# A change to a kernel

A Trainium2 kernel in raw Bass. Each change is traced through the code before it is run; then its result is given, and at the end why.

## The inputs

The reference program's inputs, by name, type and shape:

~~~text
L0_attn_x: float32 [16, 512, 128]
L0_attn_W_kv: float32 [128, 32]
L0_attn_g_kv: float32 [32]
L0_attn_W_kdec: float32 [32, 128]
L0_attn_W_vdec: float32 [32, 128]
L0_attn_W_q: float32 [128, 64]
L0_attn_W_qdec: float32 [64, 128]
L0_attn_W_krope: float32 [128, 512]
L0_attn_W_qrope: float32 [64, 512]
L0_attn_W_o: float32 [128, 128]
L0_ffn_router_w: float32 [16, 128]
L0_ffn_correction_bias: float32 [16]
L0_ffn_gate_w: float32 [16, 128, 32]
L0_ffn_up_w: float32 [16, 128, 32]
L0_ffn_down_w: float32 [16, 32, 128]
L0_ffn_shared_gate_w: float32 [256, 128]
L0_ffn_shared_up_w: float32 [256, 128]
L0_ffn_shared_down_w: float32 [128, 256]
~~~

## The kernel

This version passes the check below. Parts that the changes do not touch are left out, as marked.

~~~python
import concourse.bass as bass
from concourse import mybir
from contextlib import ExitStack
B, T, C = 16, 512, 128
NH, HD, RD = 16, 8, 32
FD = HD + RD
QR, KR = 64, 32
E, NG, HE = 16, 4, 32
EG = E // NG
TOPG, TOPK = 2, 4
HS = 256
P = 128
NT = T // P
RMS_EPS, LN_EPS = 1e-6, 1e-5
BH = P // FD
FR = BH * FD
SLOTS = (2 * NH + BH - 1) // BH * BH
FB = SLOTS // BH
HG = 4
GROUPS = NH // HG
PAIRS = NH // 2
SCALE = 1.0 / float(FD) ** 0.5
HIDDEN = -1e30
SLOT = 32
VW = HD + 1
PS = 5
MAX_STEPS = (((0, 3, 0),), ((0, 2, 0), (0, 0, 384)), ((1, 3, 0),), ((1, 2, 0), (1, 0, 384)),
             ((0, 1, 0), (1, 1, 256)))
EXP_STEPS = (((0, 0, 0),), ((0, 1, 0), (0, 3, 384)), ((1, 0, 0),), ((1, 1, 0), (1, 3, 384)),
             ((0, 2, 0), (1, 2, 256)))
SB = PS * PAIRS
HALVES = 2
CHUNKS = 6
AHEAD = 13
def steady_steps():
    at = [[] for _ in range(SB)]
    def put(step, *item):
        at[step].append(item)
    put(0, "load_x", 1, 0, 0)
    put(0, "load_residual", -1, 0, 0)
    for n in range(CHUNKS):
        put(n // 2, "stack", 0, 1, n)
        put(22 + n, "stack", 1, 0, n)
    put(1, "turn_x", 1, 0, 0)
    put(2, "latents", 1, 0, 0)
    put(5, "values", 0, 0, 0)
    for t, (k, q, c, f) in enumerate(((3, 4, 5, (7, 8, 9)), (6, 8, 9, (12, 13, 14)),
                                      (10, 11, 14, (16, 17, 18)), (15, 16, 17, (19, 20, 21)))):
        put(k, "k_rope", 1, t, 0)
        put(q, "q_rope", 1, t, 0)
        put(c, "contents", 1, t, 0)
        for n in range(3):
            put(f[n], "features", 1, t, n)
    for g in range(GROUPS):
        put((10 * g + 13) % SB, "pv", 0 if 10 * g + 13 < SB else -1, g, 0)
        put((10 * g + 15) % SB, "turn", 0 if 10 * g + 15 < SB else -1, g, 0)
        put((10 * g - 3) % SB, "rows", 0 if g else 1, g, 0)
    put(6, "turn_heads", -1, 0, 0)
    put(7, "project_out", -1, 0, 0)
    put(9, "x1", -1, 0, 0)
    put(11, "turn_x1", -1, 0, 0)
    put(12, "logits", -1, 0, 0)
    for n in range(7):
        put(21 + 2 * n, "route", -1, n, 0)
    steps = []
    for n in range(SB):
        m = n + AHEAD
        steps.append(("max", m // SB, m % SB // PS, m % PS))
        steps += at[n]
        steps.append(("exp", 0, n // PS, n % PS))
    return steps
STEADY = steady_steps()
ITEMS = {phase: [item for item in STEADY if item[1] in batches] for phase, batches in
         (("before", (1,)), ("first", (0, 1)), ("steady", (-1, 0, 1)), ("last", (-1, 0)), ("after", (-1,)))}
SCRATCH = ("turn_x", "latents", "k_rope", "q_rope", "contents", "features", "turn_heads",
           "project_out", "turn_x1", "logits")
SCRATCH_BANKS = (2, 3)
def scratch_uses(b, phase):
    def uses(p):
        return [item for item in ITEMS[p] if item[0] in SCRATCH]
    n0, n1, n2, n3 = (len(uses(p)) // 2 for p in ("before", "first", "steady", "last"))
    start = {"before": 0, "first": n0, "steady": n2 * (b - 1) + (n0 + n1), "last": n0 + n1 + n2 * (B - 2),
             "after": n0 + n1 + n2 * (B - 2) + n3}[phase]
    return {item: (n % 2, start + (n // 2 + 1)) for n, item in enumerate(uses(phase))}
def slots_of(n, i, half):
    heads = [h for h in range(NH * half // HALVES, NH * (half + 1) // HALVES) if (n * NH + h) % BH == i]
    return heads[0], heads[-1] + 1, (n * NH + heads[0]) // BH, (n * NH + heads[-1]) // BH + 1
STACKED = 16 * CHUNKS * BH
FE = E * HE
FH = FE + HS
HB = FH // P
ROUTED = FE // P
def chunk_items():
    items = []
    for n, block in enumerate([*range(ROUTED, HB), *range(ROUTED)]):
        items.append(("hidden", n, block))
        if n >= HB - NT:
            items.append(("down", n - (HB - NT), 0))
        if n == 3:
            items.append(("split", 0, 0))
    items += [("weights", 0, 0), ("norm", 0, 0)]
    return items
CHUNK_ITEMS = chunk_items()
def count_of(c):
    return c // 2 + 1
def after(engine, semaphore, value):
    if not isinstance(value, int) or value > 0:
        engine.wait_ge(semaphore, value)
def mla_moe_kernel(nc, x, w_qkv, w_kvdec, g_kv, w_qdec, w_krope, w_qrope, w_o, router, bias,
                   gate, up, down, sgate, sup, sdown, cos, sin, out, x1_dram, x1t_dram, cw_dram):
    f32, f32r, bf16 = mybir.dt.float32, mybir.dt.float32r, mybir.dt.bfloat16
    ALU, ACT, AX = mybir.AluOpType, mybir.ActivationFunctionType, mybir.AxisListType
    ctx = ExitStack()
    def sb(name, shape, dt=f32):
        return ctx.enter_context(nc.sbuf_tensor(name, shape, dt))
    def sem(name):
        return ctx.enter_context(nc.semaphore(name))
    with ctx:
# ... lines 119 to 133 left out
        lower = sb("lower", [P, E, E])
# ... lines 135 to 150 left out
        va = sb("va", [P, NT, NH * VW + SLOT - VW])
        probs = sb("probs", [P, 2, 2 * PS, T])
        nm = sb("nm", [P, 2, NT, HG])
        rows = sb("rows", [HG, 1, 2, T], f32r)
        ot = sb("ot", [P, T])
        rs = sb("rs", [P, NT, HG])
        on = sb("on", [P, NT, NH, HD])
# ... lines 158 to 166 left out
        sbias = sb("sbias", [P, NT, E])
        t2 = sb("t2", [P, 8, NT * NG])
        gmask = sb("gmask", [P, NT, NG])
        masked = sb("masked", [P, NT, E])
        above = sb("above", [P, E, E])
        equal = sb("equal", [P, E, E])
        rank = sb("rank", [P, NT, E])
# ... lines 174 to 176 left out
        psum = ctx.enter_context(nc.psum_tensor("psum", [P, 8, T], f32))
# ... lines 178 to 180 left out
        CONSTS = 9
# ... lines 182 to 194 left out
        s_mxr = sem("maxima_taken")
        s_nmt = sem("maxima_transposed")
        s_mh = sem("max_hi_ready")
        s_ml = sem("max_lo_ready")
# ... lines 199 to 201 left out
        s_msk = sem("future_zeroed")
        s_pv = sem("values_weighted")
        s_oc = sem("weighted_copied")
        s_otr = sem("weighted_transposed")
        s_rs = sem("inverse_sums_ready")
        s_on = sem("heads_normalised")
        s_var = sem("variance_ready")
        s_rstd = sem("rstd_ready")
        s_x1 = sem("x1_ready")
        s_cw = sem("expert_weights_ready")
        s_kept = sem("x1_stored")
        s_keptt = sem("x1t_stored")
        s_keptw = sem("expert_weights_stored")
        s_dve = sem("dve_chain")
        arena = probs[:, :, :, :].rearrange("p a s t -> p (a s t)")
        taken = [0]
        def view(size):
            taken[0] += size
            return arena[:, taken[0] - size:taken[0]]
# ... lines 221 to 261 left out
        def _(sp):
            for dst, src in ((wqkv[:, :], w_qkv), (wkvd[QR:QR + KR, 0:2 * P], w_kvdec), (gkv[QR:QR + KR, :], g_kv),
# ... lines 264 to 267 left out
                             (sin_sb[:, :, :], sin.rearrange("(n p) d -> p n d", p=P))):
                sp.dma_start(dst, src).then_inc(s_w, 16)
            def attend(b, phase):
                use = scratch_uses(b, phase)
                for item in ITEMS[phase]:
                    kind, d, u, k = item
                    c = b + d
                    if kind == "load_x":
                        after(sp, s_qct, c)
                        sp.dma_start(xn[:, :, :], x[c].rearrange("(n p) d -> p n d", p=P)).then_inc(s_x, 16)
                    elif kind == "load_residual":
                        after(sp, s_x1, NT * c)
                        sp.dma_start(xr[:, :, :], x[c].rearrange("(n p) d -> p n d", p=P)).then_inc(s_xr, 16)
                    elif kind == "stack":
                        if k == 0:
                            if u == 0:
                                n, made = use[("features", 1, NT - 1, 2)]
                                after(sp, s_read[n], made)
                            after(sp, s_exp, SB * c - (SB // 2 if u == 0 else 0))
                        n, part = k // 3, k % 3
                        stack, source = ((ks, (hi, lo, hi)), (qs, (hi, hi, lo)))[n]
                        for i in range(BH):
                            h0, h1, f0, f1 = slots_of(n, i, u)
                            sp.dma_start(stack[part * FD:part * FD + FD, h0:h1:BH, :].bitcast(f32),
                                         source[part][i * FD:i * FD + FD, f0:f1, :].bitcast(f32)).then_inc(s_stk[u], 16)
                    elif kind == "rows":
                        after(sp, s_mh, GROUPS * c + u + 1)
                        after(sp, s_ml, GROUPS * c + u + 1)
                        for n in range(2):
                            sp.dma_start(qs[3 * FD + n:3 * FD + n + 1, HG * u:HG * u + HG, :].bitcast(f32),
                                         rows[:, 0, n, :].bitcast(f32)).then_inc(s_row[u], 16)
                    elif kind == "turn_x1":
                        after(sp, s_x1, NT * c + NT)
                        sp.dma_start(x1_dram[c].rearrange("(n p) d -> p n d", p=P), x1[:, :, :]).then_inc(s_kept, 16)
                    elif kind == "logits":
                        n, made = use[("turn_x1", -1, 0, 0)]
                        after(sp, s_read[n], made)
                        sp.dma_start(x1t_dram[c], x1t[:, :]).then_inc(s_keptt, 16)
                    elif kind == "route" and u == 6:
                        after(sp, s_cw, c + 1)
                        sp.dma_start(cw_dram[c], cw[:, :, :].rearrange("p n e -> p (n e)")).then_inc(s_keptw, 16)
# ... lines 309 to 317 left out
            sp.wait_ge(s_keptw, 16 * B)
            sp.wait_ge(s_pv, GROUPS * B)
            for dst, src in ((w_in[:, 0, :], gate), (w_in[:, 1, :], up), (w_in[:, 2, 0:HS], sgate), (w_in[:, 2, HS:], sup),
                             (wdn[:, 0:FE].rearrange("p (k c) -> p k c", c=C), down.rearrange("(k p) c -> p k c", p=P)),
                             (wdn[:, FE:].rearrange("p (k c) -> p k c", c=C), sdown.rearrange("(k p) c -> p k c", p=P))):
                sp.dma_start(dst, src).then_inc(s_we, 16)
            def chunk(c, q):
                if not isinstance(c, int) or c + 1 < B:
                    after(sp, s_u, HB * c)
                    after(sp, s_ct, c)
                    sp.dma_start(xdt[1 - q], x1t_dram[c + 1]).then_inc(s_dxt[1 - q], 16)
                    sp.dma_start(cwd[1 - q].rearrange("p n e -> p (n e)"), cw_dram[c + 1]).then_inc(s_dxt[1 - q], 16)
                    after(sp, s_zd, c)
                    sp.dma_start(xd[1 - q], x1_dram[c + 1].rearrange("(n p) d -> p n d", p=P)).then_inc(s_dx[1 - q], 16)
                if not isinstance(c, int) or c >= 1:
                    after(sp, s_od, NT * c)
                    sp.dma_start(out[c - 1].rearrange("(n p) d -> p n d", p=P), yd[1 - q]).then_inc(s_out[1 - q], 16)
# ... lines 335 to 348 left out
        def _(pool):
            pool.memset(ident[:, :], 0.0).then_inc(s_zero, 1)
            pool.memset(identb[:, :], 0.0).then_inc(s_zero, 1)
            pool.memset(maskb[:, :], 0.0).then_inc(s_zero, 1)
            pool.memset(lower[:, :, :], 0.0).then_inc(s_zero, 1)
            pool.memset(feat[:, :, 2 * NH:, :], 0.0).then_inc(s_zero, 1)
            pool.memset(ones[:, :], 1.0).then_inc(s_const, 1)
# ... lines 356 to 364 left out
            def attend(b, phase):
                use = scratch_uses(b, phase)
                for item in ITEMS[phase]:
                    kind, d, u, k = item
                    c = b + d
                    if kind == "contents":
                        if u == 0:
                            after(pool, s_va, c)
                        after(pool, s_ms, NT * c + u + 1)
                        pool.tensor_tensor(out=rr[:, u:u + 1], in0=ms[:, u:u + 1], in1=mhalf[:, 0:1],
                                           op=ALU.pow).then_inc(s_rr, 1)
                    elif kind in ("k_rope", "q_rope"):
                        n = kind == "q_rope"
                        bank, made = use[item]
                        after(pool, s_read[bank], made)
                        rope = feat[:, u % 2, NH * n:NH * n + NH, HD:]
                        pool.tensor_tensor(out=rope, in0=rope, in1=turned[n][:, :, :], op=ALU.add).then_inc(s_rope, 1)
                    elif kind == "values":
                        after(pool, s_pv, GROUPS * c)
                        after(pool, s_vn, NT * c + NT)
                        pool.tensor_tensor(out=va[:, :, 0:NH * VW].rearrange("p n (h d) -> p n h d", h=NH)[:, :, :, 0:HD],
                                           in0=vn[:, :, :, :], in1=rr[:, :].unsqueeze(2).unsqueeze(3).to_broadcast([P, NT, NH, HD]),
                                           op=ALU.mult).then_inc(s_va, 1)
                    elif kind == "exp" and k == PS - 1:
                        after(pool, s_msk, 3 * (PAIRS * c + u))
                        after(pool, s_exp, PS * (PAIRS * c + u) + PS)
                        pool.tensor_tensor(out=tick[:, 1:2], in0=mhalf[:, 0:1], in1=mhalf[:, 0:1], op=ALU.add)
                        at = probs[:, (u // 2) % 2, :, :]
                        s = PS * (u % 2)
                        for part in (at[:, s:s + 4, 0:P], at[:, s + 1:s + 4:2, 3 * P:4 * P],
                                     at[:, s + 4, :].rearrange("p (a c) -> p a c", a=2)[:, :, 0:P]):
                            pool.affine_select(out=part, in_=part, compare_op=ALU.is_ge, fill=0.0, base=0,
                                               pattern=[[0, part.shape[1]], [1, P]],
                                               channel_multiplier=-1).then_inc(s_msk, 1)
                    elif kind == "x1":
                        after(pool, s_var, c + 1)
                        pool.tensor_tensor(out=rstd[:, :], in0=ve[:, :], in1=mhalf[:, :], op=ALU.pow).then_inc(s_rstd, 1)
            attend(-1, "before")
            attend(0, "first")
            attend(1, "steady")
            with pool.Fori(2, B - 1) as b:
                attend(b, "steady")
            attend(B - 1, "last")
            attend(B, "after")
# ... lines 409 to 416 left out
            def chunk(c, q):
                if not isinstance(c, int) or c >= 1:
                    after(pool, s_vd, c)
                    pool.tensor_tensor(out=rstd[:, :], in0=ve[:, :], in1=mhalf[:, :], op=ALU.pow).then_inc(s_rd, 1)
# ... lines 421 to 432 left out
        def _(act):
            act.wait_ge(s_const, CONSTS)
            def attend(b, phase):
                use = scratch_uses(b, phase)
                for item in ITEMS[phase]:
                    kind, d, u, k = item
                    c = b + d
                    if item in use:
                        n, made = use[item]
                        bank = psum[:, SCRATCH_BANKS[n], :]
                    if kind == "turn_x":
                        after(act, s_made[n], made)
                        act.activation(xt[:, :], bank, ACT.Copy).then_inc(s_read[n], 1)
                    elif kind == "latents":
                        after(act, s_made[n], made)
                        act.activation(qct[:, :], bank[0:QR + KR, :], ACT.Copy).then_inc(s_qct, 1)
                        act.activation(sq[:, :], bank[0:QR + KR, :], ACT.Square).then_inc(s_read[n], 1)
                    elif kind == "contents":
                        after(act, s_va, c)
                        after(act, s_rr, NT * c + u + 1)
                        parts = bank[:, 0:3 * P].rearrange("p (n h d) -> p n h d", n=3, h=NH)
                        act.activation(vn[:, u, :, :], parts[:, 2, :, :], ACT.Copy).then_inc(s_vn, 1)
                        act.activation(feat[:, u % 2, NH:2 * NH, 0:HD], parts[:, 0, :, :], ACT.Copy)
                        act.activation(feat[:, u % 2, 0:NH, 0:HD], parts[:, 1, :, :], ACT.Copy,
                                       scale=rr[:, u:u + 1]).then_inc(s_read[n], 1)
                    elif kind == "features":
                        if u == 0 and k == 0:
                            for half in range(HALVES):
                                after(act, s_stk[half], STACKED * c)
                        after(act, s_made[n], made)
                        f0, f1 = 4 * k, min(4 * k + 4, FB)
                        act.activation(hi[0:FR, f0:f1, u * P:u * P + P],
                                       bank[0:FR, 0:(f1 - f0) * P].rearrange("p (f t) -> p f t", t=P),
                                       ACT.Copy).then_inc(s_hi, 1)
                    elif kind == "exp":
                        m = PS * u + k
                        if m % (2 * PS) == 0:
                            after(act, s_pv, GROUPS * c + u // 2 - 1)
                        after(act, s_st, SB * c + m + 1)
                        act.activation(probs[:, (u // 2) % 2, PS * (u % 2) + k, :], psum[:, 4 + m % 2, :], ACT.Exp,
                                       scale=SCALE).then_inc(s_exp, 1)
                    elif kind == "rows":
                        after(act, s_row[(u - 1) % GROUPS], 32 * c + 32 if u else 32 * c)
                        after(act, s_nmt, GROUPS * c + u + 1)
                        act.activation(rows[:, 0, 0, :], psum[0:HG, 7, :], ACT.Copy).then_inc(s_mh, 1)
                    elif kind == "pv":
                        after(act, s_otr, GROUPS * c + u)
                        after(act, s_pv, GROUPS * c + u + 1)
                        act.activation(ot[:, :], psum[:, 6, :], ACT.Copy).then_inc(s_oc, 1)
                    elif kind == "turn_heads":
                        after(act, s_keptt, 16 * c)
                        after(act, s_made[n], made)
                        act.activation(ont[:, :], bank, ACT.Copy).then_inc(s_read[n], 1)
                    elif kind == "turn_x1":
                        after(act, s_made[n], made)
                        act.activation(x1t[:, :], bank, ACT.Copy).then_inc(s_read[n], 1)
                    elif kind == "logits":
                        after(act, s_cw, c)
                        after(act, s_made[n], made)
                        act.activation(sc[:, :, :], bank[:, 0:NT * E].rearrange("p (n e) -> p n e", n=NT), ACT.Exp,
                                       scale=-1.0).then_inc(s_read[n], 1)
# ... lines 494 to 500 left out
            act.wait_ge(s_we, 16 * 6)
            act.activation(w_hi, w_in, ACT.Copy).then_inc(s_wh, 1)
            act.wait_ge(s_pick, 3)
            act.activation(picks_r, picks, ACT.Copy).then_inc(s_wh, 1)
            def chunk(c, q):
                for kind, n, block in CHUNK_ITEMS:
                    if kind == "split" and (not isinstance(c, int) or c + 1 < B):
                        after(act, s_dxt[1 - q], 32 * count_of(c + 1))
                        after(act, s_u, HB * c)
                        act.activation(x_hi[1 - q], xdt[1 - q], ACT.Copy).then_inc(s_xh, 1)
                    elif kind == "weights" and (not isinstance(c, int) or c + 1 < B):
                        after(act, s_ct, c + 2)
                        act.activation(cw_hi[1 - q], psum[0:E, 4, :], ACT.Copy).then_inc(s_ch, 1)
                    elif kind == "hidden" and (not isinstance(c, int) or 0 <= c < B):
                        after(act, s_hu, HB * c + n - 1)
                        after(act, s_g, HB * c + n + 1)
                        act.activation(act_out[n % 2], psum[:, n % 2, :], ACT.Silu).then_inc(s_act, 1)
            chunk(-1, 1)
            chunk(0, 0)
# ... lines 520 to 526 left out
            chunk(B - 1, 1)
            chunk(B, 0)
        @block.vector
        def _(dve):
            dve.memset(ks[96:P, :, :].bitcast(f32), 1.0).then_inc(s_const, 1)
            dve.memset(va[:, :, :], 1.0).then_inc(s_const, 1)
            dve.wait_ge(s_w, 16 * 11)
            dve.tensor_scalar(wkvg[QR:QR + KR, :], wkvd[QR:QR + KR, 0:2 * P], gkv[QR:QR + KR, 0:1], None,
                              ALU.mult).then_inc(s_const, 1)
            LINKS = 37
            def attend(b, phase):
                use = scratch_uses(b, phase)
                linked = [0]
                def link(ins):
                    linked[0] += 1
                    ins.then_inc(s_dve, 1)
                    after(dve, s_dve, LINKS * (b - 1) + linked[0])
                def ranks(out_, mine, other, gt, eq, low):
                    dve.tensor_tensor(gt, other, mine, ALU.is_gt)
                    link(dve.tensor_tensor(eq, other, mine, ALU.is_equal))
                    link(dve.tensor_tensor(eq, eq, low, ALU.mult))
                    link(dve.tensor_tensor(gt, gt, eq, ALU.add))
                    link(dve.tensor_reduce(out_, gt, AX.X, ALU.add))
                for item in ITEMS[phase]:
                    kind, d, u, k = item
                    c = b + d
                    if item in use:
                        n, made = use[item]
                        bank = psum[:, SCRATCH_BANKS[n], :]
                    if kind in ("k_rope", "q_rope"):
                        which = kind == "q_rope"
                        after(dve, s_rope, 2 * (NT * c + u - 1) + which + 1)
                        after(dve, s_made[n], made)
                        src = bank.rearrange("p (h d) -> p h d", h=NH)
                        H = RD // 2
# ... lines 562 to 567 left out
                    elif kind == "contents":
                        after(dve, s_made[n], made)
                        dve.tensor_scalar(ms[:, u:u + 1], bank[:, 3 * P:3 * P + 1], 1.0 / KR, RMS_EPS,
                                          ALU.mult, ALU.add).then_inc(s_ms, 1)
                    elif kind == "features":
                        after(dve, s_hi, 3 * (NT * c + u) + k + 1)
# ... lines 574 to 576 left out
                                          hi[0:FR, f0:f1, u * P:u * P + P].bitcast(f32), ALU.subtract).then_inc(s_read[n], 1)
                    elif kind == "max":
                        m = PS * u + k
                        g = u // 2
                        if m % (2 * PS) == 0:
                            after(dve, s_nmt, GROUPS * c + g - 1)
                        after(dve, s_mx, SB * c + m + 1)
                        if k == PS - 1:
                            a = dve.tensor_reduce(nm[:, g % 2, 1, 2 * (u % 2):2 * (u % 2) + 2],
                                                  psum[:, m % 2, :].rearrange("p (a c) -> p a c", a=2), AX.X, ALU.max, negate=True)
                        else:
                            for i, qt, c0 in MAX_STEPS[k]:
                                h = 2 * (u % 2) + i
                                a = dve.tensor_reduce(nm[:, g % 2, qt, h:h + 1], psum[:, m % 2, c0:c0 + (qt + 1) * P],
                                                      AX.X, ALU.max, negate=True)
                        a.then_inc(s_mxr, 1)
                    elif kind == "rows":
                        after(dve, s_mh, GROUPS * c + u + 1)
                        dve.tensor_tensor(rows[:, 0, 1, :], psum[0:HG, 7, :], rows[:, 0, 0, :].bitcast(f32),
                                          ALU.subtract).then_inc(s_ml, 1)
                    elif kind == "turn":
                        after(dve, s_otr, GROUPS * c + u + 1)
                        heads = psum[:, 7, :].rearrange("p (n h c) -> p n h c", n=NT, h=HG)
                        dve.reciprocal(rs[:, :, :].unsqueeze(3), heads[:, :, :, HD:HD + 1]).then_inc(s_rs, 1)
                        after(dve, s_rs, GROUPS * c + u + 1)
                        dve.tensor_tensor(on[:, :, HG * u:HG * u + HG, :], heads[:, :, :, 0:HD],
                                          rs[:, :, :].unsqueeze(3).to_broadcast([P, NT, HG, HD]),
                                          ALU.mult).then_inc(s_on, 1)
                    elif kind == "project_out":
                        after(dve, s_xr, 16 * c + 16)
                        after(dve, s_made[n], made)
                        dve.tensor_tensor(z[:, :, :], bank.rearrange("p (n d) -> p n d", n=NT), xr[:, :, :],
                                          ALU.add).then_inc(s_read[n], 1)
                        after(dve, s_read[n], made)
                        for t in range(NT):
# ... lines 612 to 616 left out
                        link(a)
                        dve.tensor_scalar(ve[:, :].unsqueeze(2), mv[:, :, 1:2], LN_EPS, None, ALU.add).then_inc(s_var, 1)
                    elif kind == "x1":
                        after(dve, s_rstd, c + 1)
                        after(dve, s_kept, 16 * c)
                        for t in range(NT):
                            dve.tensor_scalar(x1[:, t, :], z[:, t, :], mv[:, t, 0:1], rstd[:, t:t + 1], ALU.subtract,
                                              ALU.mult).then_inc(s_x1, 1)
                    elif kind == "route" and u == 0:
                        n, made = use[("logits", -1, 0, 0)]
# ... lines 627 to 635 left out
                        dve.tensor_tensor(s1, a0, a1, ALU.min)
                        dve.tensor_tensor(s2, a2, a3, ALU.max)
                        link(dve.tensor_tensor(s3, a2, a3, ALU.min))
                        dve.tensor_tensor(s4, s0, s2, ALU.min)
                        link(dve.tensor_tensor(s5, s1, s3, ALU.max))
                        link(dve.tensor_tensor(s1, s0, s2, ALU.max))
                        link(dve.tensor_tensor(s3, s4, s5, ALU.max))
                        link(dve.tensor_tensor(s0, s1, s3, ALU.add))
                    elif kind == "route" and u == 1:
                        gs = t2[:, 0, :].rearrange("p (n g) -> p n g", n=NT)
                        NG2 = [P, NT, NG, NG]
                        gt, eq = (v[:, 0:NG, :].rearrange("p n (g f) -> p n g f", g=NG) for v in (above, equal))
                        ranks(gmask[:, :, :], gs.unsqueeze(3).to_broadcast(NG2), gs.unsqueeze(2).to_broadcast(NG2),
                              gt, eq, lower[:, 0:NG, 0:NG].unsqueeze(1).to_broadcast(NG2))
                        link(dve.tensor_scalar(gmask[:, :, :], gmask[:, :, :], TOPG - 0.5, -3e38, ALU.is_gt, ALU.mult))
                        link(dve.tensor_tensor(masked[:, :, :].rearrange("p n (g e) -> p (n g) e", g=NG),
                                               sbias[:, :, :].rearrange("p n (g e) -> p (n g) e", g=NG),
                                               gmask[:, :, :].rearrange("p n g -> p (n g)").unsqueeze(2).to_broadcast([P, NT * NG, EG]),
                                               ALU.add))
                    elif kind == "route" and u < 6:
                        v = masked[:, u - 2, :]
                        ranks(rank[:, u - 2, :], v.unsqueeze(2).to_broadcast([P, E, E]), v.unsqueeze(1).to_broadcast([P, E, E]),
                              above[:, :, :], equal[:, :, :], lower[:, :, :])
                    elif kind == "route":
                        link(dve.tensor_scalar(rank[:, :, :], rank[:, :, :], TOPK - 0.5, None, ALU.is_lt))
                        link(dve.tensor_tensor(rank[:, :, :], rank[:, :, :], sc[:, :, :], ALU.mult))
                        link(dve.tensor_reduce(wsum[:, 0, :], rank[:, :, :], AX.X, ALU.add))
                        link(dve.tensor_scalar(wsum[:, 0, :], wsum[:, 0, :], 1e-20, None, ALU.add))
                        link(dve.reciprocal(wsum[:, 1, :], wsum[:, 0, :]))
                        after(dve, s_keptw, 16 * c)
                        dve.tensor_tensor(cw[:, :, :], rank[:, :, :], wsum[:, 1, :].unsqueeze(2).to_broadcast([P, NT, E]),
                                          ALU.mult).then_inc(s_cw, 1)
                assert linked[0] in (0, LINKS)
            attend(-1, "before")
            attend(0, "first")
# ... lines 671 to 677 left out
            DLINKS = 2
            def chunk(c, q):
                def link(ins, n):
                    ins.then_inc(s_dvd, 1)
                    after(dve, s_dvd, DLINKS * (c - 1) + n)
                for kind, n, block in CHUNK_ITEMS:
# ... lines 684 to 690 left out
                    elif kind == "hidden" and (not isinstance(c, int) or 0 <= c < B):
                        after(dve, s_act, HB * c + n + 1)
                        after(dve, s_u, HB * c + n + 1)
                        h = hid[q][block]
                        dve.tensor_tensor(h, psum[:, 2 + n % 2, :], act_out[n % 2], ALU.mult).then_inc(s_hu, 1)
                        if block < ROUTED:
                            after(dve, s_hu, HB * c + n + 1)
                            after(dve, s_cb, ROUTED * c + block + 1)
                            dve.tensor_tensor(h, psum[:, 4 + block % 2, :], h, ALU.mult).then_inc(s_hid, 1)
                    elif kind == "norm" and (not isinstance(c, int) or c >= 1):
                        after(dve, s_dx[1 - q], 16 * count_of(c - 1))
                        after(dve, s_dn, NT * c)
                        dve.tensor_tensor(zd[1 - q], psum[:, 6 + 1 - q, :].rearrange("p (n d) -> p n d", n=NT), xd[1 - q],
                                          ALU.add).then_inc(s_zd, 1)
                        after(dve, s_zd, c)
                        for t in range(NT):
# ... lines 707 to 711 left out
                        link(a, 2)
                        dve.tensor_scalar(ve[:, :].unsqueeze(2), mv[:, :, 1:2], LN_EPS, None, ALU.add).then_inc(s_vd, 1)
                        after(dve, s_out[1 - q], 16 * (count_of(c - 1) - 1))
                        after(dve, s_rd, c)
                        for t in range(NT):
                            dve.tensor_scalar(yd[1 - q][:, t, :], zd[1 - q][:, t, :], mv[:, t, 0:1], rstd[:, t:t + 1],
                                              ALU.subtract, ALU.mult).then_inc(s_od, 1)
            chunk(-1, 1)
            chunk(0, 0)
# ... lines 721 to 730 left out
        def _(pe):
            pe.wait_ge(s_w, 16 * 11)
            pe.wait_ge(s_const, CONSTS)
            def attend(b, phase):
                use = scratch_uses(b, phase)
                def wait_use(item):
                    after(pe, s_read[use[item][0]], use[item][1])
                for item in ITEMS[phase]:
# ... lines 739 to 750 left out
                    elif kind == "latents":
                        wait_use(("turn_x", d, 0, 0))
                        pe.matmul(bank[0:QR + KR, :], wqkv[:, :], xt[:, :], start=True, stop=True).then_inc(s_made[n], 1)
                    elif kind == "k_rope":
                        pe.matmul(bank, xt[:, at], wkr[:, :], start=True, stop=True).then_inc(s_made[n], 1)
                    elif kind == "q_rope":
                        if u == 0:
                            wait_use(("latents", d, 0, 0))
                        pe.matmul(bank, qct[0:QR, at], wqr[:, :], start=True, stop=True).then_inc(s_made[n], 1)
                    elif kind == "contents":
                        pe.matmul(bank[:, 0:P], qct[0:QR, at], wqd[:, :], start=True, stop=True)
                        pe.matmul(bank[:, P:3 * P], qct[QR:QR + KR, at], wkvg[QR:QR + KR, :], start=True, stop=True)
                        pe.matmul(bank[:, 3 * P:3 * P + 1], sq[QR:QR + KR, at], ones[QR:QR + KR, :],
                                  start=True, stop=True).then_inc(s_made[n], 1)
                    elif kind == "features":
                        if k == 0:
# ... lines 767 to 769 left out
                        for f in range(4 * k, min(4 * k + 4, FB)):
                            a = pe.transpose(bank[0:FR, (f - 4 * k) * P:(f - 4 * k) * P + P],
                                             tile[:, f * FR:f * FR + FR], ident[:, :])
                        a.then_inc(s_made[n], 1)
                    elif kind == "max":
                        m = PS * u + k
                        if m % (SB // HALVES) == 0:
                            half = m // (SB // HALVES)
                            after(pe, s_stk[half], STACKED * c + STACKED)
                        after(pe, s_mxr, SB * c + m - 1)
                        for i, qt, c0 in MAX_STEPS[k]:
                            w = (qt + 1) * P
                            dst = psum[:, m % 2, c0:c0 + w]
                            pe.matmul(dst, qs[0:3 * FD, 2 * u + i, qt * P:qt * P + P],
                                      ks[0:3 * FD, 2 * u + i, 0:w], start=True, stop=False)
                            a = pe.matmul(dst[:, w - P:w], identb[:, :], maskb[:, :], start=False, stop=True)
                        a.then_inc(s_mx, 1)
                    elif kind == "rows":
                        after(pe, s_mxr, SB * c + 2 * PS * (u + 1))
                        after(pe, s_ml, GROUPS * c + u)
                        after(pe, s_on, GROUPS * c + u - 1)
                        for qt in range(NT):
                            a = pe.matmul(psum[0:HG, 7, qt * P:qt * P + P], nm[:, u % 2, qt, :], ident[:, :],
                                          start=True, stop=True)
                        a.then_inc(s_nmt, 1)
                    elif kind == "exp":
                        m = PS * u + k
                        if m % (2 * PS) == 0:
                            after(pe, s_row[u // 2], 32 * c + 32)
                        after(pe, s_exp, SB * c + m - 1)
                        for i, kt, c0 in EXP_STEPS[k]:
                            h = 2 * u + i
                            w = T - kt * P
                            a = pe.matmul(psum[:, 4 + m % 2, c0:c0 + w], ks[0:3 * FD + 2, h, kt * P:kt * P + P],
                                          qs[0:3 * FD + 2, h, kt * P:T], start=True, stop=True)
                        a.then_inc(s_st, 1)
                    elif kind == "pv":
                        if u == 0:
                            after(pe, s_va, c + 1)
                        after(pe, s_msk, 6 * (GROUPS * c + u) + 6)
                        after(pe, s_oc, GROUPS * c + u)
                        for kt in range(NT):
                            for j in range(HG):
                                i, s = j % 2, PS * (j // 2)
                                slot, c0 = ((s + 4, 2 * P * i) if kt == 2 else
                                            (s + 2 * i + (kt > 0), 3 * P if kt == 3 else 0))
                                w = T - kt * P
                                h = HG * u + j
                                a = pe.matmul(psum[SLOT * j:SLOT * j + SLOT, 6, kt * P:T], va[:, kt, h * VW:h * VW + SLOT],
                                              probs[:, u % 2, slot, c0:c0 + w], start=kt == 0, stop=kt == NT - 1)
                        a.then_inc(s_pv, 1)
                    elif kind == "turn":
                        after(pe, s_oc, GROUPS * c + u + 1)
                        after(pe, s_ml, GROUPS * c + u + 2 if phase != "after" else GROUPS * B)
                        after(pe, s_on, GROUPS * c + u)
                        for qt in range(NT):
                            a = pe.transpose(psum[:, 7, qt * P:qt * P + P], ot[:, qt * P:qt * P + P], ident[:, :])
                        a.then_inc(s_otr, 1)
                    elif kind == "turn_heads":
                        after(pe, s_on, GROUPS * c + GROUPS)
                        for t in range(NT):
                            a = pe.transpose(bank[:, t * P:t * P + P], on[:, t, :, :].rearrange("p h d -> p (h d)"), ident[:, :])
                        a.then_inc(s_made[n], 1)
                    elif kind == "project_out":
# ... lines 834 to 842 left out
                    elif kind == "logits":
                        wait_use(("turn_x1", d, 0, 0))
                        for t in range(NT):
                            a = pe.matmul(bank[:, t * E:t * E + E], x1t[:, t * P:t * P + P], rw[:, :], start=True, stop=True)
# ... lines 847 to 853 left out
            attend(B, "after")
            pe.wait_ge(s_mxr, SB * B)
            pe.wait_ge(s_exp, SB * B)
            pe.wait_ge(s_on, GROUPS * B)
            pe.wait_ge(s_cw, B)
            pe.wait_ge(s_we, 16 * 6)
            pe.wait_ge(s_wl, 1)
            pe.wait_ge(s_wh, 2)
            def split_product(dst, cols, q):
                which, at = cols // T, slice(cols % T, cols % T + P)
                pe.matmul(dst, w_hi[:, which, at], x_hi[q], start=True, stop=False)
                pe.matmul(dst, w_hi[:, which, at], x_lo[q], start=False, stop=False)
                return pe.matmul(dst, w_lo[:, which, at], x_hi[q], start=False, stop=True)
            def chunk(c, q):
                for kind, n, block in CHUNK_ITEMS:
# ... lines 869 to 874 left out
                    elif kind == "hidden" and (not isinstance(c, int) or 0 <= c < B):
# ... lines 876 to 879 left out
                        after(pe, s_act, HB * c + n - 1)
                        split_product(psum[:, n % 2, :], at, q).then_inc(s_g, 1)
                        after(pe, s_hu, HB * c + n - 1)
                        split_product(psum[:, 2 + n % 2, :], at + step, q).then_inc(s_u, 1)
                        if block < ROUTED:
                            if block == 0:
# ... lines 886 to 889 left out
                            pe.matmul(dst, picks_r[:, cols], cw_hi[q], start=True, stop=False)
                            pe.matmul(dst, picks_r[:, cols], cw_lo[q], start=False, stop=True).then_inc(s_cb, 1)
                    elif kind == "down" and (not isinstance(c, int) or c >= 1):
                        if n == 0:
# ... lines 894 to 911 left out
def kernel(**inputs):
# ... lines 913 to 945 left out
    for name, v in arrays.items():
        sent["in_" + name] = _np.ascontiguousarray(v)
        args.append(nc.dram_tensor("in_" + name, v.shape, f32, kind="ExternalInput").ap())
    args.append(nc.dram_tensor("out_0", (B, T, C), f32, kind="ExternalOutput").ap())
    args.append(nc.dram_tensor("x1_kept", (B, T, C), f32, kind="Internal").ap())
    args.append(nc.dram_tensor("x1t_kept", (B, C, T), f32, kind="Internal").ap())
    args.append(nc.dram_tensor("weights_kept", (B, P, NT * E), f32, kind="Internal").ap())
# ... lines 953 to 956 left out
~~~

## The check

Each version is built for the chip and then run in the instruction-level simulator with its race detector on. The run must end, and the outputs must be finite and agree with the reference within bounds. A version can fail by a data race, a semaphore race, a deadlock, NaN or inf, wrong values, a read of memory that it has not written, or a refusal by the build. The simulator fills memory that was never written with NaN and refuses most reads of bytes that still belong to an earlier tile.

## Change 1, to the kernel above

~~~diff
--- before.py
+++ after.py
@@ -40,12 +40,12 @@
     put(0, "load_residual", -1, 0, 0)
     for n in range(CHUNKS):
         put(n // 2, "stack", 0, 1, n)
-        put(22 + n, "stack", 1, 0, n)
+        put(20 + n // 2, "stack", 1, 0, n)
     put(1, "turn_x", 1, 0, 0)
     put(2, "latents", 1, 0, 0)
     put(5, "values", 0, 0, 0)
-    for t, (k, q, c, f) in enumerate(((3, 4, 5, (7, 8, 9)), (6, 8, 9, (12, 13, 14)),
-                                      (10, 11, 14, (16, 17, 18)), (15, 16, 17, (19, 20, 21)))):
+    for t, (k, q, c, f) in enumerate(((3, 4, 4, (8, 9, 9)), (5, 6, 7, (11, 12, 13)),
+                                      (10, 11, 12, (14, 15, 16)), (13, 14, 15, (17, 18, 19)))):
         put(k, "k_rope", 1, t, 0)
         put(q, "q_rope", 1, t, 0)
         put(c, "contents", 1, t, 0)
@@ -58,10 +58,10 @@
     put(6, "turn_heads", -1, 0, 0)
     put(7, "project_out", -1, 0, 0)
     put(9, "x1", -1, 0, 0)
-    put(11, "turn_x1", -1, 0, 0)
-    put(12, "logits", -1, 0, 0)
+    put(20, "turn_x1", -1, 0, 0)
+    put(21, "logits", -1, 0, 0)
     for n in range(7):
-        put(21 + 2 * n, "route", -1, n, 0)
+        put(24 + 2 * n, "route", -1, n, 0)
     steps = []
     for n in range(SB):
         m = n + AHEAD
@@ -82,6 +82,8 @@
     start = {"before": 0, "first": n0, "steady": n2 * (b - 1) + (n0 + n1), "last": n0 + n1 + n2 * (B - 2),
              "after": n0 + n1 + n2 * (B - 2) + n3}[phase]
     return {item: (n % 2, start + (n // 2 + 1)) for n, item in enumerate(uses(phase))}
+MAX_BANKS = (0, 1, 6)
+MAX_FREE = {m % 3: m + 1 - SB for m in range(SB - 3, SB)}
 def slots_of(n, i, half):
     heads = [h for h in range(NH * half // HALVES, NH * (half + 1) // HALVES) if (n * NH + h) % BH == i]
     return heads[0], heads[-1] + 1, (n * NH + heads[0]) // BH, (n * NH + heads[-1]) // BH + 1
@@ -208,6 +210,10 @@
         s_var = sem("variance_ready")
         s_rstd = sem("rstd_ready")
         s_x1 = sem("x1_ready")
+        s_pool = sem("pool_chain")
+        s_above = sem("rank_terms_ready")
+        s_rank = sem("ranks_ready")
+        s_masked = sem("groups_masked")
         s_cw = sem("expert_weights_ready")
         s_kept = sem("x1_stored")
         s_keptt = sem("x1t_stored")
@@ -396,6 +402,20 @@
                             pool.affine_select(out=part, in_=part, compare_op=ALU.is_ge, fill=0.0, base=0,
                                                pattern=[[0, part.shape[1]], [1, P]],
                                                channel_multiplier=-1).then_inc(s_msk, 1)
+                    elif kind == "route" and 2 <= u < 6:
+                        n = NT * c + u - 2
+                        v = masked[:, u - 2, :]
+                        mine, other = v.unsqueeze(2).to_broadcast([P, E, E]), v.unsqueeze(1).to_broadcast([P, E, E])
+                        after(pool, s_masked, c + 1)
+                        after(pool, s_rank, n)
+                        pool.tensor_tensor(out=above[:, :, :], in0=other, in1=mine, op=ALU.is_gt)
+                        pool.tensor_tensor(out=equal[:, :, :], in0=other, in1=mine, op=ALU.is_equal).then_inc(s_pool, 1)
+                        after(pool, s_pool, 2 * n + 1)
+                        pool.tensor_tensor(out=equal[:, :, :], in0=equal[:, :, :], in1=lower[:, :, :],
+                                           op=ALU.mult).then_inc(s_pool, 1)
+                        after(pool, s_pool, 2 * n + 2)
+                        pool.tensor_tensor(out=above[:, :, :], in0=above[:, :, :], in1=equal[:, :, :],
+                                           op=ALU.add).then_inc(s_above, 1)
                     elif kind == "x1":
                         after(pool, s_var, c + 1)
                         pool.tensor_tensor(out=rstd[:, :], in0=ve[:, :], in1=mhalf[:, :], op=ALU.pow).then_inc(s_rstd, 1)
@@ -478,7 +498,7 @@
                     elif kind == "pv":
                         after(act, s_otr, GROUPS * c + u)
                         after(act, s_pv, GROUPS * c + u + 1)
-                        act.activation(ot[:, :], psum[:, 6, :], ACT.Copy).then_inc(s_oc, 1)
+                        act.activation(ot[:, :], psum[:, 7, :], ACT.Copy).then_inc(s_oc, 1)
                     elif kind == "turn_heads":
                         after(act, s_keptt, 16 * c)
                         after(act, s_made[n], made)
@@ -533,7 +553,7 @@
             dve.wait_ge(s_w, 16 * 11)
             dve.tensor_scalar(wkvg[QR:QR + KR, :], wkvd[QR:QR + KR, 0:2 * P], gkv[QR:QR + KR, 0:1], None,
                               ALU.mult).then_inc(s_const, 1)
-            LINKS = 37
+            LINKS = 20
             def attend(b, phase):
                 use = scratch_uses(b, phase)
                 linked = [0]
@@ -541,12 +561,6 @@
                     linked[0] += 1
                     ins.then_inc(s_dve, 1)
                     after(dve, s_dve, LINKS * (b - 1) + linked[0])
-                def ranks(out_, mine, other, gt, eq, low):
-                    dve.tensor_tensor(gt, other, mine, ALU.is_gt)
-                    link(dve.tensor_tensor(eq, other, mine, ALU.is_equal))
-                    link(dve.tensor_tensor(eq, eq, low, ALU.mult))
-                    link(dve.tensor_tensor(gt, gt, eq, ALU.add))
-                    link(dve.tensor_reduce(out_, gt, AX.X, ALU.add))
                 for item in ITEMS[phase]:
                     kind, d, u, k = item
                     c = b + d
@@ -583,11 +597,11 @@
                         after(dve, s_mx, SB * c + m + 1)
                         if k == PS - 1:
                             a = dve.tensor_reduce(nm[:, g % 2, 1, 2 * (u % 2):2 * (u % 2) + 2],
-                                                  psum[:, m % 2, :].rearrange("p (a c) -> p a c", a=2), AX.X, ALU.max, negate=True)
+                                                  psum[:, MAX_BANKS[m % 3], :].rearrange("p (a c) -> p a c", a=2), AX.X, ALU.max, negate=True)
                         else:
                             for i, qt, c0 in MAX_STEPS[k]:
                                 h = 2 * (u % 2) + i
-                                a = dve.tensor_reduce(nm[:, g % 2, qt, h:h + 1], psum[:, m % 2, c0:c0 + (qt + 1) * P],
+                                a = dve.tensor_reduce(nm[:, g % 2, qt, h:h + 1], psum[:, MAX_BANKS[m % 3], c0:c0 + (qt + 1) * P],
                                                       AX.X, ALU.max, negate=True)
                         a.then_inc(s_mxr, 1)
                     elif kind == "rows":
@@ -645,18 +659,24 @@
                         gs = t2[:, 0, :].rearrange("p (n g) -> p n g", n=NT)
                         NG2 = [P, NT, NG, NG]
                         gt, eq = (v[:, 0:NG, :].rearrange("p n (g f) -> p n g f", g=NG) for v in (above, equal))
-                        ranks(gmask[:, :, :], gs.unsqueeze(3).to_broadcast(NG2), gs.unsqueeze(2).to_broadcast(NG2),
-                              gt, eq, lower[:, 0:NG, 0:NG].unsqueeze(1).to_broadcast(NG2))
+                        mine, other = gs.unsqueeze(3).to_broadcast(NG2), gs.unsqueeze(2).to_broadcast(NG2)
+                        after(dve, s_rank, NT * c)
+                        dve.tensor_tensor(gt, other, mine, ALU.is_gt)
+                        link(dve.tensor_tensor(eq, other, mine, ALU.is_equal))
+                        link(dve.tensor_tensor(eq, eq, lower[:, 0:NG, 0:NG].unsqueeze(1).to_broadcast(NG2), ALU.mult))
+                        link(dve.tensor_tensor(gt, gt, eq, ALU.add))
+                        link(dve.tensor_reduce(gmask[:, :, :], gt, AX.X, ALU.add))
                         link(dve.tensor_scalar(gmask[:, :, :], gmask[:, :, :], TOPG - 0.5, -3e38, ALU.is_gt, ALU.mult))
-                        link(dve.tensor_tensor(masked[:, :, :].rearrange("p n (g e) -> p (n g) e", g=NG),
-                                               sbias[:, :, :].rearrange("p n (g e) -> p (n g) e", g=NG),
-                                               gmask[:, :, :].rearrange("p n g -> p (n g)").unsqueeze(2).to_broadcast([P, NT * NG, EG]),
-                                               ALU.add))
-                    elif kind == "route" and u < 6:
-                        v = masked[:, u - 2, :]
-                        ranks(rank[:, u - 2, :], v.unsqueeze(2).to_broadcast([P, E, E]), v.unsqueeze(1).to_broadcast([P, E, E]),
-                              above[:, :, :], equal[:, :, :], lower[:, :, :])
-                    elif kind == "route":
+                        dve.tensor_tensor(masked[:, :, :].rearrange("p n (g e) -> p (n g) e", g=NG),
+                                          sbias[:, :, :].rearrange("p n (g e) -> p (n g) e", g=NG),
+                                          gmask[:, :, :].rearrange("p n g -> p (n g)").unsqueeze(2).to_broadcast([P, NT * NG, EG]),
+                                          ALU.add).then_inc(s_masked, 1)
+                    elif kind == "route" and u >= 3:
+                        n = NT * c + u - 3
+                        after(dve, s_above, n + 1)
+                        dve.tensor_reduce(rank[:, u - 3, :], above[:, :, :], AX.X, ALU.add).then_inc(s_rank, 1)
+                    if kind == "route" and u == 6:
+                        after(dve, s_rank, NT * c + NT)
                         link(dve.tensor_scalar(rank[:, :, :], rank[:, :, :], TOPK - 0.5, None, ALU.is_lt))
                         link(dve.tensor_tensor(rank[:, :, :], rank[:, :, :], sc[:, :, :], ALU.mult))
                         link(dve.tensor_reduce(wsum[:, 0, :], rank[:, :, :], AX.X, ALU.add))
@@ -776,10 +796,10 @@
                         if m % (SB // HALVES) == 0:
                             half = m // (SB // HALVES)
                             after(pe, s_stk[half], STACKED * c + STACKED)
-                        after(pe, s_mxr, SB * c + m - 1)
+                        after(pe, s_mxr, SB * c + (m - 2 if m >= 3 else MAX_FREE[m]))
                         for i, qt, c0 in MAX_STEPS[k]:
                             w = (qt + 1) * P
-                            dst = psum[:, m % 2, c0:c0 + w]
+                            dst = psum[:, MAX_BANKS[m % 3], c0:c0 + w]
                             pe.matmul(dst, qs[0:3 * FD, 2 * u + i, qt * P:qt * P + P],
                                       ks[0:3 * FD, 2 * u + i, 0:w], start=True, stop=False)
                             a = pe.matmul(dst[:, w - P:w], identb[:, :], maskb[:, :], start=False, stop=True)
@@ -807,7 +827,8 @@
                         if u == 0:
                             after(pe, s_va, c + 1)
                         after(pe, s_msk, 6 * (GROUPS * c + u) + 6)
-                        after(pe, s_oc, GROUPS * c + u)
+                        after(pe, s_ml, GROUPS * c + u + 2 if phase != "after" else GROUPS * B)
+                        after(pe, s_on, GROUPS * c + u)
                         for kt in range(NT):
                             for j in range(HG):
                                 i, s = j % 2, PS * (j // 2)
@@ -815,13 +836,11 @@
                                             (s + 2 * i + (kt > 0), 3 * P if kt == 3 else 0))
                                 w = T - kt * P
                                 h = HG * u + j
-                                a = pe.matmul(psum[SLOT * j:SLOT * j + SLOT, 6, kt * P:T], va[:, kt, h * VW:h * VW + SLOT],
+                                a = pe.matmul(psum[SLOT * j:SLOT * j + SLOT, 7, kt * P:T], va[:, kt, h * VW:h * VW + SLOT],
                                               probs[:, u % 2, slot, c0:c0 + w], start=kt == 0, stop=kt == NT - 1)
                         a.then_inc(s_pv, 1)
                     elif kind == "turn":
                         after(pe, s_oc, GROUPS * c + u + 1)
-                        after(pe, s_ml, GROUPS * c + u + 2 if phase != "after" else GROUPS * B)
-                        after(pe, s_on, GROUPS * c + u)
                         for qt in range(NT):
                             a = pe.transpose(psum[:, 7, qt * P:qt * P + P], ot[:, qt * P:qt * P + P], ident[:, :])
                         a.then_inc(s_otr, 1)
~~~

### Trace

1. The diff in order, without judgement.
- `steady_steps`: the stack items of half 0 go from steps 22..27 to 20, 20, 21, 21, 22, 22. Some of the k_rope/q_rope/contents/features steps change in each of the four tiles; tile 0 has contents at 4 where it had 5.
- `MAX_BANKS = (0, 1, 6)` and `MAX_FREE`: the max scores rotate over three PSUM banks.
- New semaphores s_pool, s_above, s_rank, s_masked.
- Pool: new route items u = 2..5 on `above`, `equal`, `lower`, `masked`.
- ACT pv reads bank 7 where it read bank 6.
- DVE: LINKS 37 to 20; `ranks` is removed; max reads `MAX_BANKS[m % 3]`; route is split between Pool and DVE.
- PE: the max wait and banks change; pv writes bank 7 and takes the s_ml and s_on waits from turn; its s_oc wait goes.

2. Order of the moved items. SB = 5 * 8 = 40. Every engine walks the same list. Within a step the items stand in put order:
- 3: k_rope t0
- 4: q_rope t0, contents t0
- 5: values, k_rope t1
- 6: q_rope t1
- 7: contents t1
- 8: features (0,0); 9: (0,1), (0,2)
- 10: k_rope t2
- 11: features (1,0), q_rope t2
- 12: features (1,1), contents t2
- 13: features (1,2), k_rope t3
- 14: features (2,0), q_rope t3
- 15: features (2,1), contents t3
- 16: features (2,2)
- 17..19: features of t3

3. Is `feat[:, u % 2]` still free before reuse? Tile 2 starts at 10, after the features of tile 0 at 9. Tile 3 starts at 13, with features (1,2) earlier in that same step. DVE waits `after(dve, s_made[n], made)` on the rope matmul, which PE issues behind those transposes. The Trainium skill (TensorE page) states that matmuls complete in program order, so that wait covers them. The s_rope order k0 q0 k1 q1 k2 q2 k3 q3 is kept, as `2 * (NT * c + u - 1) + which + 1` needs. Closed.

4. Contents of tile 0 now precedes values. Do any waits tie the two? On Pool:
`if kind == "contents": if u == 0: after(pool, s_va, c)`, with c = b + d and d = 1.
The increment is on Pool too, under `values`: `op=ALU.mult).then_inc(s_va, 1)`, with d = 0.
The wait protects rr: values of batch b reads `rr[:, :]`, and contents of batch b + 1 overwrites it. So contents of b + 1 asks for s_va >= b + 1, that is, for values of batches 0..b.

5. By hand, phase "before", b = -1: only d = 1 items. Contents t0 has c = 0; `after` skips a value of 0. Values is absent, since its d is 0. s_va stays 0.
Phase "first", b = 0: d in (0, 1). Pool meets k_rope t0 at step 3, q_rope t0 at step 4, then contents t0 at step 4 with c = 1: `after(pool, s_va, 1)`. s_va is 0. Its only printed increment so far would be values with c = 0, at step 5, later in Pool's own stream. Pool stands at the wait and never reaches it.
Before the change, both items were at step 5. `put(5, "values", 0, 0, 0)` runs before the tile loop, so values came first.

6. Could another engine raise s_va? The printed users of s_va are Pool's wait, ACT's `after(act, s_va, c)` in contents, PE's `after(pe, s_va, c + 1)` in pv, and the single `then_inc` in values. The `va` memset on DVE increments s_const. Parts of the Pool block are left out: 356 to 364 stand before attend, and 409 to 416 and the lines from 421 on stand behind its calls. The unchanged count c for batches 0..c-1, which passed, leaves no room for an extra early increment: it would let contents of batch 1 pass its wait before values of batch 0 is done with `rr`. So the wait at step 4 has no satisfier. ACT contents waits on the same value and stops as well, and PE pv at step 13 also needs s_va >= 1.

7. Does the build get that far? Link count: the old total of 37 held 6 in route 1, 16 in routes 2..5, and 5 in route 6, which leaves 10 elsewhere. The new total is 10 + 5 + 5 = 20, so `assert linked[0] in (0, LINKS)` holds. The scratch item counts are unchanged. Pool's new operands are SBUF tiles, none in PSUM, and is_gt, is_equal, mult and add are plain two-input elementwise ops. `lower` is memset and finished before CONSTS. No refusal shows.

8. The three max banks. Max m reuses the bank of m - 3, so it needs count m - 2, as written. At the wrap, MAX_FREE is {1: -2, 2: -1, 0: 0}: m = 0 follows 39 in bank 0 and needs 40c; m = 1 follows 37 and needs 40c - 2; m = 2 follows 38 and needs 40c - 1. Correct. Bank 6 goes to the second part only behind `pe.wait_ge(s_mxr, SB * B)`.

9. Bank 7 now holds rows, pv and turn. With G = 4c + u: rows G + 1 at 10G + 7, pv G at 10G + 13, turn G at 10G + 15, rows G + 2 at 10G + 17. Pv waits s_ml >= G + 2, so the DVE read of rows G + 1 is over, and the ACT read too, as DVE itself waits on s_mh. It waits s_on >= G for the reads of turn G - 1. Turn waits s_oc >= G + 1 for ACT's copy. Rows G + 2 waits s_on >= G + 1. Closed, and the dropped s_oc wait is implied by s_on through the turn.

10. Route handoff. Pool term n waits s_rank >= n before overwriting `above`; DVE waits s_above >= n + 1 before the reduce; route 1 waits s_rank >= 4c before using `above` and `equal`. Pool reads of `equal` follow s_pool waits 2n + 1 and 2n + 2. `above` from is_gt is read by the add three instructions on, with no increment of its own, but behind Pool's waits on s_pool 2n + 1, which is_equal raises after it, and 2n + 2. Batch 0's route runs in the next phase, behind step 5, so it is never reached.

11. Stacks of half 0 at step 20 wait s_exp >= 40c - 20 with c = b + 1, i.e. 40b + 20, which the exp items of steps 0..19 supply, and features (3,2) at 19. Closed.

12. Weighing. The banks, link counts and new handoffs hold in the printed lines. The move of contents t0 to step 4 makes Pool wait for its own later values instruction. This holds on every schedule, in the first attended batch. The "before" phase shows no race ahead of it. The forecast is a hang.

Verdict before the run: it deadlocks (chance of passing: 2 in 100).

### Result

The version was refused by the build.

~~~text
AssertionError: tensor_tensor on nc.gpsimd: is_gt with in0 dt.float32, in1 dt.float32 and out dt.float32 has no Pool-engine datapath: with a floating-point out the Pool engine runs only pow, or add, subtract and mult on floating-point inputs (neuron-cc: NCC_IBIR766 "the Pool engine only supports pow/add/subtract/mult for float TensorTensor", or NCC_IXCG966 / NCC_IXCG083 when in0 is a 32- or 64-bit integer); use nc.vector.tensor_tensor
  line 972, in kernel: mla_moe_kernel(nc, *args)
  line 354, in mla_moe_kernel: @block.gpsimd
  line 424, in _: attend(1, "steady")
  line 411, in attend: pool.tensor_tensor(out=above[:, :, :], in0=other, in1=mine, op=ALU.is_gt)
~~~

## Trying a fix

The message refuses the Pool `is_gt` into `above`: with a floating-point output Pool runs only pow, add, subtract and mult. The next line's `is_equal` has the same fault. Change 1 moved both to Pool; step 7 of the trace passed them. The build stopped at `attend(1, "steady")`, where routing first occurs, so nothing was simulated. Steps 4 to 6 give a second fault: contents of tile 0 at step 4 waits for `s_va`, raised by values at step 5 of the same Pool stream. A repair can compare on an engine that has these operations and hand the result over, and it must put values before contents. DVE ran both comparisons before, and Pool can keep mult and add. Moving values to step 4 keeps the new contents step; pv of the previous batch stands at step 3.

~~~diff
--- before.py
+++ after.py
@@ -44,5 +44,5 @@
     put(1, "turn_x", 1, 0, 0)
     put(2, "latents", 1, 0, 0)
-    put(5, "values", 0, 0, 0)
+    put(4, "values", 0, 0, 0)
     for t, (k, q, c, f) in enumerate(((3, 4, 4, (8, 9, 9)), (5, 6, 7, (11, 12, 13)),
                                       (10, 11, 12, (14, 15, 16)), (13, 14, 15, (17, 18, 19)))):
@@ -215,4 +215,5 @@
         s_rank = sem("ranks_ready")
         s_masked = sem("groups_masked")
+        s_cmp = sem("comparisons_ready")
         s_cw = sem("expert_weights_ready")
         s_kept = sem("x1_stored")
@@ -405,14 +406,8 @@
                     elif kind == "route" and 2 <= u < 6:
                         n = NT * c + u - 2
-                        v = masked[:, u - 2, :]
-                        mine, other = v.unsqueeze(2).to_broadcast([P, E, E]), v.unsqueeze(1).to_broadcast([P, E, E])
-                        after(pool, s_masked, c + 1)
-                        after(pool, s_rank, n)
-                        pool.tensor_tensor(out=above[:, :, :], in0=other, in1=mine, op=ALU.is_gt)
-                        pool.tensor_tensor(out=equal[:, :, :], in0=other, in1=mine, op=ALU.is_equal).then_inc(s_pool, 1)
-                        after(pool, s_pool, 2 * n + 1)
+                        after(pool, s_cmp, n + 1)
                         pool.tensor_tensor(out=equal[:, :, :], in0=equal[:, :, :], in1=lower[:, :, :],
                                            op=ALU.mult).then_inc(s_pool, 1)
-                        after(pool, s_pool, 2 * n + 2)
+                        after(pool, s_pool, n + 1)
                         pool.tensor_tensor(out=above[:, :, :], in0=above[:, :, :], in1=equal[:, :, :],
                                            op=ALU.add).then_inc(s_above, 1)
@@ -672,8 +667,16 @@
                                           gmask[:, :, :].rearrange("p n g -> p (n g)").unsqueeze(2).to_broadcast([P, NT * NG, EG]),
                                           ALU.add).then_inc(s_masked, 1)
-                    elif kind == "route" and u >= 3:
-                        n = NT * c + u - 3
-                        after(dve, s_above, n + 1)
-                        dve.tensor_reduce(rank[:, u - 3, :], above[:, :, :], AX.X, ALU.add).then_inc(s_rank, 1)
+                    elif kind == "route" and u >= 2:
+                        n = NT * c + u - 2
+                        if u >= 3:
+                            after(dve, s_above, n)
+                            dve.tensor_reduce(rank[:, u - 3, :], above[:, :, :], AX.X, ALU.add).then_inc(s_rank, 1)
+                        if u < 6:
+                            v = masked[:, u - 2, :]
+                            mine, other = v.unsqueeze(2).to_broadcast([P, E, E]), v.unsqueeze(1).to_broadcast([P, E, E])
+                            after(dve, s_masked, c + 1)
+                            after(dve, s_rank, n)
+                            dve.tensor_tensor(above[:, :, :], other, mine, ALU.is_gt)
+                            dve.tensor_tensor(equal[:, :, :], other, mine, ALU.is_equal).then_inc(s_cmp, 1)
                     if kind == "route" and u == 6:
                         after(dve, s_rank, NT * c + NT)
~~~

Pool keeps only mult and add. `s_cmp` counts one comparison pair per tile, `s_pool` one product, and `s_above` and `s_rank` return the buffers before DVE overwrites them. `LINKS` stays 20, since none of the moved instructions is linked. Values now precedes contents on Pool, and its pv stands earlier. One semaphore is added. The remaining risk is in left-out lines, such as aliased tiles or waits tied to the old steps; the printed handoffs close, so a pass is likelier than not. Chance of passing: 82 in 100.

The patched version passed the check.

The run confirms that the patched version builds, ends without a detected race and agrees with the reference; it was not run on a chip. The patch cures the refusal and gives up only one part of the change: the two comparisons per tile on Pool. The product, the sum, the three max banks and the bank 7 sharing stay. No run tested the `values` hunk alone, so the hang it removes rests on the printed order.

## Why change 1 failed

The rule that decides the case comes from the build's own message: a float32 `tensor_tensor` on Pool may not compare. It covers both comparisons because `above`, `equal` and `masked` come from `sb(...)`, whose default is `dt=f32`. Before the change, `ranks` issued them on `dve`, and the printed Pool `tensor_tensor` calls used only pow, add and mult.

On a chip. The build refuses this version, so no program exists and nothing reaches a chip.

The trace in hindsight. Step 7 went wrong. It called "is_gt, is_equal, mult and add" plain two-input elementwise ops and concluded "No refusal shows". It checked the memory and the link count, and took a plain two-input elementwise form as enough for Pool, without checking the ALU op against the dtypes. No Pool `tensor_tensor` printed before the change compares, and that contrast should have raised the question of each op with its float32 output. The link arithmetic of that step is right: 10 + 5 + 5 = 20, and the patched version keeps that total.

Steps 4 to 6 name a second fault that the printed code supports. It was not run in isolation, because the build refused first. The patched version does not have it: `put(4, "values", 0, 0, 0)` runs before the tile loop, so values precedes contents within step 4. Step 12 forecast this hang, but a build refusal comes before any run.

To carry over. When a change moves `tensor_tensor` calls from DVE to Pool, check each ALU op against its input and output dtypes. By the build's message, with a floating-point output Pool runs only pow, or add, subtract and mult on floating-point inputs. Every other op is refused there, and that includes comparisons such as is_gt and is_equal.
